# Moving the layer-norm inverse square root chain (both stages) from the GpSimd engine to the Vector engine

A Trainium2 kernel in raw Bass, reviewed for correctness before it was run.

## The reference

~~~python
import numpy as np
import jax
import jax.numpy as jnp
def _softmax(x, axis=-1):
    return jax.nn.softmax(x, axis=axis)
def _gelu(x):
    return jax.nn.gelu(x, approximate=True)
def _silu(x):
    return jax.nn.silu(x)
def _sigmoid(x):
    return jax.nn.sigmoid(x)
def _layernorm(x, axis=-1, eps=1e-05):
    m = jnp.mean(x, axis=axis, keepdims=True)
    v = jnp.var(x, axis=axis, keepdims=True)
    return (x - m) / jnp.sqrt(v + eps)
def _scatter_add(tgt, idx, src, axis=0):
    return tgt.at[idx].add(src)
def _segment_sum(src, seg, n):
    return jax.ops.segment_sum(src, seg, n)
kernel_name = 'mk_flamingo_gated_d1_seqx_r2_279a30'
def setup_inputs(seed: int=0):
    np.random.seed(seed)
    _w = jnp.asarray
    def _rec_inputs():
        import jax
        import jax.numpy as jnp
        _rk = jax.random.key(seed)
        x = -0.0002928 + 1 * jax.random.normal(jax.random.fold_in(_rk, 1), (8, 512, 512), jnp.float32)
        _lenS = 512 - jax.random.randint(jax.random.fold_in(_rk, 7), (8,), 0, max(1, 512 // 4) + 1, jnp.int32)
        _lenS2 = 512 - jax.random.randint(jax.random.fold_in(_rk, 8), (8,), 0, max(1, 512 // 4) + 1, jnp.int32)
        _ctx_1024P = jax.random.normal(jax.random.fold_in(_rk, 11), (8, 16, 512), jnp.float32)
        _ctx_1024c = jax.random.dirichlet(jax.random.fold_in(_rk, 511), 0.3 * jnp.ones((16,), jnp.float32), (8, 512))
        _ctx_1024t = jnp.einsum('bsk,bkd->bsd', _ctx_1024c, _ctx_1024P)
        _ctx_1024t = _ctx_1024t * jax.lax.rsqrt(jnp.mean(jnp.square(_ctx_1024t)) + 1e-12) * 0.953939
        ctx_1024 = -1.39393e-06 + 0.999914 * (_ctx_1024t + 0.3 * jax.random.normal(jax.random.fold_in(_rk, 611), (8, 512, 512), jnp.float32))
        _validS = jnp.arange(512)[None, :] < _lenS[:, None]
        _validS2 = jnp.arange(512)[None, :] < _lenS2[:, None]
        _causal = jnp.tril(jnp.ones((512, 512), dtype=bool))
        mask_SxS2_bk1 = jnp.broadcast_to(_validS2[0:1, :], (512, 512))
        _g = jax.random.normal(jax.random.fold_in(_rk, 9001), (2, 1), jnp.float32)
        _g = jnp.sign(_g) * jnp.maximum(jnp.abs(_g), 1.0) + (_g == 0) * 1.0
        g_xattn = _g[0]
        g_ffn = _g[1]
        return (x, ctx_1024, mask_SxS2_bk1, g_xattn, g_ffn)
    x, ctx_1024, mask_SxS2_bk1, g_xattn, g_ffn = _rec_inputs()
    def _L0_xattn_setup():
        import jax, jax.numpy as jnp
        import numpy as np
        EMBED_DIM = 512
        NUM_HEADS = 16
        HEAD_DIM = EMBED_DIM // NUM_HEADS
        key = jax.random.key(seed)
        ks = jax.random.split(key, 12)
        B, S, D = (2, 1024, EMBED_DIM)
        sc = 1.0 / np.sqrt(D)
        inp = {'query': jax.random.normal(ks[0], (B, S, D), jnp.float32), 'key': jax.random.normal(ks[1], (B, S, D), jnp.float32), 'value': jax.random.normal(ks[2], (B, S, D), jnp.float32), 'attn_mask': jnp.triu(jnp.ones((S, S), dtype=bool), k=1), 'q_w': jax.random.normal(ks[3], (D, D), jnp.float32) * sc, 'q_b': jnp.zeros((D,), jnp.float32), 'k_w': jax.random.normal(ks[4], (D, D), jnp.float32) * sc, 'k_b': jnp.zeros((D,), jnp.float32), 'v_w': jax.random.normal(ks[5], (D, D), jnp.float32) * sc, 'v_b': jnp.zeros((D,), jnp.float32), 'o_w': jax.random.normal(ks[6], (D, D), jnp.float32) * sc, 'o_b': jnp.zeros((D,), jnp.float32)}
        return inp
    _L0_xattn_all = _L0_xattn_setup()
    _L0_xattn_in = {k: v for k, v in _L0_xattn_all.items() if k in ('q_w', 'q_b', 'k_w', 'k_b', 'v_w', 'v_b', 'o_w', 'o_b')}
    del _L0_xattn_all
    def _L0_ffn_setup():
        import jax, jax.numpy as jnp
        import numpy as np
        DIM = 512
        def _reference_tuple_inner(x, W_r, W_k, W_v, mu_r, mu_k):
            B, T, C = x.shape
            x_prev = jnp.concatenate([jnp.zeros((B, 1, C), x.dtype), x[:, :-1, :]], axis=1)
            xr = mu_r * x + (1.0 - mu_r) * x_prev
            xk = mu_k * x + (1.0 - mu_k) * x_prev
            r = jax.nn.sigmoid(jnp.einsum('btc,dc->btd', xr, W_r))
            k = jnp.einsum('btc,dc->btd', xk, W_k)
            k_act = jnp.square(jax.nn.relu(k))
            out = r * jnp.einsum('btc,dc->btd', k_act, W_v)
            new_state = x[:, -1, :]
            return (out, new_state)
        key = jax.random.key(seed)
        ks = jax.random.split(key, 6)
        B, T, C = (8, 1024, DIM)
        x = jax.random.normal(ks[0], (B, T, C), dtype=jnp.float32)
        s = 1.0 / np.sqrt(C)
        W_r = jax.random.uniform(ks[1], (C, C), jnp.float32, -s, s)
        W_k = jax.random.uniform(ks[2], (C, C), jnp.float32, -s, s)
        W_v = jax.random.uniform(ks[3], (C, C), jnp.float32, -s, s)
        mu_r = jax.random.uniform(ks[4], (C,), jnp.float32)
        mu_k = jax.random.uniform(ks[5], (C,), jnp.float32)
        return {'x': x, 'W_r': W_r, 'W_k': W_k, 'W_v': W_v, 'mu_r': mu_r, 'mu_k': mu_k}
    _L0_ffn_all = _L0_ffn_setup()
    _L0_ffn_in = {k: v for k, v in _L0_ffn_all.items() if k in ('W_r', 'W_k', 'W_v', 'mu_r', 'mu_k')}
    del _L0_ffn_all
    return {'x': x, 'ctx_1024': ctx_1024, 'mask_SxS2_bk1': mask_SxS2_bk1, 'g_xattn': g_xattn, 'g_ffn': g_ffn, 'L0_xattn_q_w': _L0_xattn_in['q_w'], 'L0_xattn_q_b': _L0_xattn_in['q_b'], 'L0_xattn_k_w': _L0_xattn_in['k_w'], 'L0_xattn_k_b': _L0_xattn_in['k_b'], 'L0_xattn_v_w': _L0_xattn_in['v_w'], 'L0_xattn_v_b': _L0_xattn_in['v_b'], 'L0_xattn_o_w': _L0_xattn_in['o_w'], 'L0_xattn_o_b': _L0_xattn_in['o_b'], 'L0_ffn_W_r': _L0_ffn_in['W_r'], 'L0_ffn_W_k': _L0_ffn_in['W_k'], 'L0_ffn_W_v': _L0_ffn_in['W_v'], 'L0_ffn_mu_r': _L0_ffn_in['mu_r'], 'L0_ffn_mu_k': _L0_ffn_in['mu_k']}
def reference(x, ctx_1024, mask_SxS2_bk1, g_xattn, g_ffn, L0_xattn_q_w, L0_xattn_q_b, L0_xattn_k_w, L0_xattn_k_b, L0_xattn_v_w, L0_xattn_v_b, L0_xattn_o_w, L0_xattn_o_b, L0_ffn_W_r, L0_ffn_W_k, L0_ffn_W_v, L0_ffn_mu_r, L0_ffn_mu_k):
    import jax
    import jax.numpy as jnp
    def _L0_xattn_ref(query, key, value, attn_mask, q_w, q_b, k_w, k_b, v_w, v_b, o_w, o_b):
        import jax, jax.numpy as jnp
        import numpy as np
        EMBED_DIM = 512
        NUM_HEADS = 16
        HEAD_DIM = EMBED_DIM // NUM_HEADS
        B, S, D = query.shape
        H, hd = (NUM_HEADS, HEAD_DIM)
        def proj(x, w, b):
            y = jnp.einsum('bsd,ed->bse', x, w) + b
            return y.reshape(B, S, H, hd).transpose(0, 2, 1, 3)
        Q = proj(query, q_w, q_b)
        K = proj(key, k_w, k_b)
        V = proj(value, v_w, v_b)
        scores = jnp.einsum('bhqd,bhkd->bhqk', Q, K) / jnp.sqrt(jnp.float32(hd))
        scores = jnp.where(attn_mask, jnp.float32(-1000000000.0), scores)
        attn = jax.nn.softmax(scores, axis=-1)
        ctx = jnp.einsum('bhqk,bhkd->bhqd', attn, V)
        ctx = ctx.transpose(0, 2, 1, 3).reshape(B, S, D)
        out = jnp.einsum('bsd,ed->bse', ctx, o_w) + o_b
        return out
    def _L0_ffn_ref(x, W_r, W_k, W_v, mu_r, mu_k):
        import jax, jax.numpy as jnp
        import numpy as np
        DIM = 512
        def _reference_tuple_inner(x, W_r, W_k, W_v, mu_r, mu_k):
            B, T, C = x.shape
            x_prev = jnp.concatenate([jnp.zeros((B, 1, C), x.dtype), x[:, :-1, :]], axis=1)
            xr = mu_r * x + (1.0 - mu_r) * x_prev
            xk = mu_k * x + (1.0 - mu_k) * x_prev
            r = jax.nn.sigmoid(jnp.einsum('btc,dc->btd', xr, W_r))
            k = jnp.einsum('btc,dc->btd', xk, W_k)
            k_act = jnp.square(jax.nn.relu(k))
            out = r * jnp.einsum('btc,dc->btd', k_act, W_v)
            new_state = x[:, -1, :]
            return (out, new_state)
        return _reference_tuple_inner(x, W_r, W_k, W_v, mu_r, mu_k)[0]
    x = x + jnp.tanh(g_xattn[0]) * _L0_xattn_ref(_layernorm(x, axis=-1), ctx_1024, ctx_1024, mask_SxS2_bk1, L0_xattn_q_w, L0_xattn_q_b, L0_xattn_k_w, L0_xattn_k_b, L0_xattn_v_w, L0_xattn_v_b, L0_xattn_o_w, L0_xattn_o_b)
    x = x + jnp.tanh(g_ffn[0]) * _L0_ffn_ref(_layernorm(x, axis=-1), L0_ffn_W_r, L0_ffn_W_k, L0_ffn_W_v, L0_ffn_mu_r, L0_ffn_mu_k)
    return x
_drawn_inputs = setup_inputs
def setup_inputs(seed=0):
    import zlib
    import numpy as np
    out = dict(_drawn_inputs(seed))
    spreads = {'L0_xattn_q_b': (0.0, 0.505),
     'L0_xattn_k_b': (0.0, 0.8),
     'L0_xattn_v_b': (0.0, 0.1),
     'L0_xattn_o_b': (0.0, 0.1)}
    factors = {'L0_ffn_W_r': 3.332, 'L0_ffn_mu_r': 7.588}
    for name, (base, spread) in spreads.items():
        noise = np.random.default_rng([zlib.crc32(name.encode()), seed]).standard_normal(out[name].shape)
        drawn = base * np.exp(spread * noise) if base else spread * noise
        out[name] = jnp.asarray(drawn.astype(out[name].dtype))
    for name, factor in factors.items():
        out[name] = (out[name] * factor).astype(out[name].dtype)
    return out
~~~

## The kernel before

This version passed the check below.

Parts that the change does not touch are left out, as marked.

~~~python
from contextlib import ExitStack
import concourse.bass as bass
from concourse import mybir
F32 = mybir.dt.float32
F32R = mybir.dt.float32r
BF16 = mybir.dt.bfloat16
U8 = mybir.dt.uint8
I32 = mybir.dt.int32
ALU = mybir.AluOpType
ACT = mybir.ActivationFunctionType
P = 128
B, S, D = 8, 512, 512
NH, HD = 16, 32
CH = D // P
TT = S // P
GH = P // HD
GROUPS = NH // GH
TILES = GH * TT
EPS = 1e-5
SCALE = 1.0 / float(HD) ** 0.5
MASKED = 2.0 ** 100
RSQRT_MAGIC = float(0x5F3759DF)
NEWTON = 3
TERMS = 3
END = TILES + 1
def parts(kind, n, *steps):
    return {step: [(kind, n, part, len(steps))] for part, step in enumerate(steps)}
PE_SIDE = [
# ... lines 29 to 36 left out
def out_side(lag, r_step):
    table = [{} for _ in range(GROUPS)]
    for c in range(GROUPS):
        for step, items in PE_SIDE[c].items():
            for kind, n, part, of in items:
                if part == of - 1:
                    at = step + 1 + (lag if kind != "V" else 0)
                    table[c].setdefault(at if at < TILES else END, []).append((kind, n))
        table[c][r_step] = [("R", (c - 1) % GROUPS)] + table[c].get(r_step, [])
    return table
STATS_STEPS = (8, 10, 12, 14)
HI_STEP, LO_STEP = 1, 2
HI_SIDE, LO_SIDE = out_side(0, HI_STEP), out_side(1, LO_STEP)
EARLY = LO_STEP + 1
C_ITEMS, T_ITEMS = [("C", n) for n in range(CH)], [("T", n) for n in range(TT)]
PROLOGUE = C_ITEMS + [("K", 0)] + T_ITEMS + [("Q", 0), ("V", 0), ("V", 1), ("Q", 1)]
NEXT_BATCH = C_ITEMS + T_ITEMS + [("Q", 4), ("K", 4), ("V", 0), ("V", 1), ("Q", 5)]
ORDER = [item for c in range(GROUPS) for item in
         [i[:2] for step in range(END) for i in PE_SIDE[c].get(step, []) if i[2] == 0] + [("R", c)]]
ORDER_LAST = [item for item in ORDER if item not in NEXT_BATCH]
SIDE_BANKS = 3
SIDE_PER_BATCH = len(ORDER)
MM_PER_BATCH, MM_PROLOGUE = (len([i for i in items if i[0] != "C"]) for items in (ORDER, PROLOGUE))
HI_PER_BATCH, HI_PROLOGUE = (len([i for i in items if i[0] != "V"]) for items in (ORDER, PROLOGUE))
assert SIDE_PER_BATCH % SIDE_BANKS == 0
SM_RING, P_RING, S_BANKS = 4, 4, 2
HEAD = 1
DMA_HEAD = 16
STACK_DMAS = 3
UNIT = 256
UM = UNIT // P
SPLIT_W2 = ((2, END), (3, 3), (3, 10), (3, END))
FIRST_CONTEXT = (3, 1)
FIRST_O = (3, 4, 5, 6, 7, 8)
FIRST_RESIDUAL = (3, 9)
FIRST_NORM = (3, 15)
def build(nc, x, ctxT, mask, g_xattn, g_ffn, wq, bq, wk, bk, wv, bv, wo, bo, wr, wkk, wvv, mur, muk, ident_d, out,
# ... lines 74 to 77 left out
    def sem(name):
        return keep.enter_context(nc.semaphore(name))
    def sb(stack, name, shape, dt=F32):
        return stack.enter_context(nc.sbuf_tensor(name, shape, dt))
    with keep:
        banks = [keep.enter_context(nc.psum_tensor(f"bank{i}", [P, 512], F32)) for i in range(8)]
# ... lines 84 to 93 left out
        stats2 = sb(keep, "stats2", [P, UM, 6])
        mv2 = sb(keep, "mv2", [P, UM, 2])
        var_eps2 = sb(keep, "var_eps2", [P, UM])
        newton2 = sb(keep, "newton2", [P, UM])
        rstd2 = sb(keep, "rstd2", [P, UM])
        w1_hi = [sb(stage1, f"w{n}_hi", [P, CH, D], F32R) for n in "qkv"]
        w1_lo = [sb(stage1, f"w{n}_lo", [P, CH, D], F32R) for n in "qkv"]
# ... lines 101 to 117 left out
        stats = sb(stage1, "stats", [P, TT, 6])
        mv = sb(stage1, "mv", [P, TT, 2])
        var_eps = sb(stage1, "var_eps", [P, TT])
        newton = sb(stage1, "newton", [P, TT])
        rstd = sb(stage1, "rstd", [P, TT])
        mask_u8 = probs[:].rearrange("p r k -> p (r k)").bitcast(U8)[:, 0:TT * S].rearrange("p (t k) -> p t k", t=TT)
        stage1.close()
# ... lines 125 to 138 left out
        relu = sb(stage2, "relu", [P, UM, D])
        kact = sb(stage2, "kact", [P, UM, D])
        kact_hi = sb(stage2, "kact_hi", [P, CH, UNIT], F32R)
        kact_lo = sb(stage2, "kact_lo", [P, CH, UNIT], F32R)
        recept = sb(stage2, "recept", [P, UM, D])
        o_sb = sb(stage2, "o_sb", [P, 2, UM, D])
        stage2.close()
        s_bank, pt_bank, pv_bank, side_bank = banks[0:2], banks[2:4], banks[4], banks[5:8]
        k_bank, r_bank, v_bank, o_bank = banks[0:2], banks[2:4], (banks[4], banks[7]), banks[5:7]
        small_ld, bias_ld, bv_ld = sem("small_ld"), sem("bias_ld"), sem("bv_ld")
        unused = sem("unused")
        ident_ld = sem("ident_ld")
        mask_ld = sem("mask_ld")
        w_ld = [sem(f"w_ld{n}") for n in range(3)]
        consts = sem("consts")
        mask_done = sem("mask_done")
        w_hi_done, w_lo_done = sem("w_hi_done"), sem("w_lo_done")
        x_ld, c_ld = sem("x_ld"), sem("c_ld")
        bn_done, mv_done, pool_chain, xhat_done = sem("bn_done"), sem("mv_done"), sem("pool_chain"), sem("xhat_done")
        side_mm, side_hi, side_done = sem("side_mm"), sem("side_hi"), sem("side_done")
        stacked = [[sem(f"{n}_stacked_head{j}") for j in range(GH)] for n in "qk"]
        s_mm, s_min, p_exp, p_tr = sem("s_mm"), sem("s_min"), sem("p_exp"), sem("p_tr")
        pt_out = [sem("pt_out_dve"), sem("pt_out_act")]
        rden_calc, rden_ready = sem("rden_calc"), sem("rden_ready")
        ctx_st = [sem("ctx_st0"), sem("ctx_st1")]
        w2_ld = [sem("w2_ld0"), sem("w2_ld1")]
        w2_hi_done, w2_lo_done = sem("w2_hi_done"), [sem(f"w2_lo_done{n}") for n in range(4)]
        c2_ld, x2_ld = [sem("c2_ld0"), sem("c2_ld1")], [sem("x2_ld0"), sem("x2_ld1")]
        c2_hi, c2_lo, xb_done = sem("c2_hi"), sem("c2_lo"), sem("xb_done")
        o_mm, x1_done, bn2_done, mv2_done = sem("o_mm"), sem("x1_done"), sem("bn2_done"), sem("mv2_done")
        pool_chain2, xh_done, t_mm, xT_done, carry_done = (
            sem("pool_chain2"), sem("xh_done"), sem("t_mm"), sem("xT_done"), sem("carry_done"))
        diff_done, mix_done, mixhi_done, mixlo_done = sem("diff_done"), [sem("mixk"), sem("mixr")], [
            sem("mixk_hi"), sem("mixr_hi")], [sem("mixk_lo"), sem("mixr_lo")]
        k_mm, r_mm, v_mm = sem("k_mm"), sem("r_mm"), sem("v_mm")
        relu_done, kact_done, kacthi_done, kactlo_done, recept_done = (
            sem("relu_done"), sem("kact_done"), sem("kacthi_done"), sem("kactlo_done"), sem("recept_done"))
        y_done, o_done = sem("y_done"), sem("o_done")
        out_st = [sem("out_st0"), sem("out_st1")]
        def side_no(b, item):
            if b is None:
                return PROLOGUE.index(item)
            order = ORDER_LAST if isinstance(b, int) and b == B - 1 else ORDER
            return b * SIDE_PER_BATCH + len(PROLOGUE) + order.index(item)
        def side_bank_of(b, item):
            if b is None:
                return side_bank[PROLOGUE.index(item) % SIDE_BANKS]
            order = ORDER_LAST if isinstance(b, int) and b == B - 1 else ORDER
            return side_bank[(len(PROLOGUE) + order.index(item)) % SIDE_BANKS]
        def mm_no(b, item):
            order = PROLOGUE if b is None else ORDER_LAST if isinstance(b, int) and b == B - 1 else ORDER
            at = [i for i in order if i[0] != "C"].index(item)
            return at if b is None else b * MM_PER_BATCH + MM_PROLOGUE + at
        def hi_no(b, item):
            if b is None:
                return [i for i in PROLOGUE if i[0] != "V"].index(item)
            order = [i for i in (ORDER_LAST if isinstance(b, int) and b == B - 1 else ORDER) if i[0] != "V"]
            return b * HI_PER_BATCH + HI_PROLOGUE + order.index(item)
        def done(number):
            return number + 1 + SIDE_BANKS
        def listed(table, b, c, step):
            return [i for i in table[c].get(step, []) if not (is_last(b) and i[:2] in NEXT_BATCH)
                    and not (c == 0 and i[:2] == ("R", GROUPS - 1))]
        def previous_r(b, c):
            return done(side_no(b, ("R", c - 1))) if c else b * SIDE_PER_BATCH + len(PROLOGUE) + SIDE_BANKS
        def is_last(b):
            return isinstance(b, int) and b == B - 1
        def tile_no(b, c, i):
            return b * (GROUPS * TILES) + (c * TILES + i)
# ... lines 208 to 210 left out
        def blocks(bank):
            return bank[:].rearrange("p (a t) -> p a t", a=TT)
        def apart(engine):
            engine.sem_inc(unused, 1)
        CHAIN = 3 + 4 * NEWTON
        block = keep.enter_context(nc.Block())
        @block.sync
        def _(sp):
# ... lines 219 to 246 left out
            def q_hi_count(b, n):
                return b * HI_PER_BATCH + HI_PROLOGUE if n == 1 else hi_no(b, ("Q", n)) + 1
            def q_lo_count(b, n):
                return done(b * SIDE_PER_BATCH + len(PROLOGUE) - 1) if n == 1 else done(side_no(b, ("Q", n)))
            def stack_q(b, n, heads):
                sp.wait_ge(side_hi, q_hi_count(b, n))
                apart(sp)
                stack_rows("Q", n, (0, 1), qk_hi[0], heads)
                sp.wait_ge(side_done, q_lo_count(b, n))
                apart(sp)
                stack_rows("Q", n, (2,), qk_lo[0], heads)
            def stack_k(b, n, heads):
                sp.wait_ge(side_done, done(side_no(b, ("K", n))))
                apart(sp)
                for j in heads:
                    stack_rows("K", n, (0, 2), qk_hi[1], (j,))
                    stack_rows("K", n, (1,), qk_lo[1], (j,))
            def stack_group(b, n):
                first = GH if n == GROUPS - 1 else GH - 1
                stack_q(b, n, range(first))
                stack_k(b, n, (0,))
                if first < GH:
                    stack_q(b, n, (first,))
                stack_k(b, n, range(1, GH))
            stack_k(None, 0, range(GH))
            for j in range(GH):
                stack_q(None, 0, (j,))
            def load_unit(b, h):
                sp.dma_start(c_raw[:, h], ctx_dram[bass.ds(b * D, D), :].rearrange("(a p) t -> p a t", p=P)[
# ... lines 276 to 283 left out
            def store_context(b, c):
                sp.wait_ge(side_done, done(side_no(b, ("R", c))))
                apart(sp)
                sp.dma_start(ctx_dram[bass.ds(b * D + c * P, P), :], ctx_sb[:, c % 2, :]).then_inc(ctx_st[c % 2], 16)
            def batch(b):
                for c in range(GROUPS):
                    if c == 0 and not is_last(b):
                        sp.wait_ge(side_done, done(b * SIDE_PER_BATCH + len(PROLOGUE) - 1))
                        apart(sp)
# ... lines 293 to 336 left out
        def _(pe):
# ... lines 338 to 347 left out
            def side(b, kind, n, part, of):
# ... lines 349 to 354 left out
                if part == 0 and ((kind, n) in (("Q", 0), ("Q", 4), ("K", 0), ("K", 4)) or kind == "V" and n < 2):
                    pe.wait_ge(side_done, done(side_no(b, ("T", TT - 1) if kind == "Q" else ("C", CH - 1))))
                if kind == "T":
                    pe.wait_ge(xhat_done, (0 if b is None else b + 1) * TT + n + 1)
                    for a in range(CH):
                        mm = nc.tensor.transpose(bank[:, a * P:(a + 1) * P], x_rows[:, n, a * P:(a + 1) * P], ident[:])
# ... lines 361 to 446 left out
            def transposes(b, h):
# ... lines 448 to 452 left out
                for m in range(UM):
                    pe.wait_ge(xh_done, u * UM + m + 1)
                    for a in range(CH):
                        mm = nc.tensor.transpose(k_bank[m][:, a * P:(a + 1) * P], xh[:, m, a * P:(a + 1) * P], ident[:])
                    mm.then_inc(t_mm, 1)
            with pe.Fori(0, B - 1) as b:
                batch(b)
# ... lines 460 to 510 left out
        def _(act):
            def split_w(n):
                act.wait_ge(w_ld[n], 16)
                nc.scalar.mul(w1_hi[n][:], pT[:, n], -SCALE if n == 0 else 1.0).then_inc(w_hi_done, 1)
            def side(b, kind, n):
                item = (kind, n)
# ... lines 517 to 519 left out
                if kind in "QK" and not (b is None and n == 0):
                    for copied in stacked["QK".index(kind)]:
                        act.wait_ge(copied, ((0 if b is None else b * GROUPS) + n) * STACK_DMAS * 16)
                if kind == "R":
                    act.wait_ge(ctx_st[n % 2], (b * 2 + n // 2) * 16 + DMA_HEAD)
                if kind == "C":
                    if n == 0:
                        act.wait_ge(c_ld, (0 if b is None else b + 1) * 16 + 16)
                        if b is not None:
                            act.wait_ge(side_mm, mm_no(b, ("K", GROUPS - 1)) + 1)
# ... lines 530 to 555 left out
            for kind, n in PROLOGUE:
# ... lines 557 to 563 left out
                if (kind, n) == ("Q", 0):
                    act.wait_ge(consts, 1)
                side(None, kind, n)
                if (kind, n) == ("Q", 0):
                    act.wait_ge(small_ld, 16 * 5)
                    nc.scalar.activation(tg[:], gates[:], ACT.Tanh).then_inc(consts, 1)
            def tile_step(b, c, i):
                for kind, n in listed(HI_SIDE, b, c, i):
                    side(b, kind, n)
                if not (is_last(b) and c == GROUPS - 1 and i + 1 >= TILES):
                    exp(b, c, i + 1)
                if i % 2:
                    probs_out(b, c, i)
            def early_steps(b):
                for i in range(EARLY):
                    tile_step(b, 0, i)
                    if i == HI_STEP and not isinstance(b, int):
                        side(b - 1, "R", GROUPS - 1)
            def batch(b):
                for c in range(GROUPS):
                    for i in range(EARLY if c == 0 else 0, TILES):
                        tile_step(b, c, i)
                        if is_last(b) and (c, i) in SPLIT_W2:
# ... lines 587 to 593 left out
                    if is_last(b) and c == GROUPS - 1:
                        context_hi(0, 1)
                if not is_last(b):
                    early_steps(b + 1)
            def split_w2(n):
                act.wait_ge(w2_ld[n % 2], 16 * (n // 2 + 1))
                nc.scalar.copy(w2_hi[n][:], w2_raw[:, n % 2]).then_inc(w2_hi_done, 1)
            def context_hi(b, h):
                act.wait_ge(c2_ld[h], b * 16 + 16)
                if isinstance(b, int) and b + h == 0:
                    for copied in (*stacked[0], *stacked[1]):
                        act.wait_ge(copied, B * GROUPS * STACK_DMAS * 16)
# ... lines 606 to 611 left out
            def xT_out(b, h):
                u = b * 2 + h
                if h == 1:
                    act.wait_ge(xT_done, u * UM)
                    nc.scalar.copy(xT[:, 1, :, 0:1], xT[:, 0, :, UNIT:UNIT + 1]).then_inc(carry_done, 1)
                for m in range(UM):
                    act.wait_ge(t_mm, u * UM + m + 1)
                    nc.scalar.copy(xT[:, h, :, 1 + m * P:1 + (m + 1) * P], blocks(k_bank[m])).then_inc(xT_done, 1)
            xT_out(0, 0)
            side(B - 1, "R", GROUPS - 1)
# ... lines 622 to 624 left out
            def step2(b, h):
# ... lines 626 to 631 left out
                nc.scalar.copy(kact_hi[:].rearrange("p a t -> p (a t)"),
                               kact[:].rearrange("p m d -> p (m d)")).then_inc(kacthi_done, 1)
                if not is_last(b):
                    context_hi(b + 1, h)
                act.wait_ge(y_done, u * UM + HEAD)
                for m in range(UM):
                    act.wait_ge(r_mm, u * UM + m + 1)
                    nc.scalar.activation(recept[:, m], r_bank[m][:], ACT.Sigmoid).then_inc(recept_done, 1)
                if not (h and is_last(b)):
                    nb, nh = (b, 1) if h == 0 else (b + 1, 0)
                    xT_out(nb, nh)
                    mixed_hi(nb, nh, 0)
                    mixed_hi(nb, nh, 1)
            mixed_hi(0, 0, 0)
            mixed_hi(0, 0, 1)
            with act.Fori(0, B - 1) as b:
                step2(b, 0)
                step2(b, 1)
            step2(B - 1, 0)
            step2(B - 1, 1)
        @block.vector
        def _(dve):
            def split_w(n):
                dve.wait_ge(w_hi_done, 1 + (1, 0, 2).index(n))
                nc.vector.scalar_tensor_tensor(out=w1_lo[n][:], in0=pT[:, n], scalar=-SCALE if n == 0 else 1.0,
                                               in1=w1_hi[n][:], op0=ALU.mult, op1=ALU.subtract).then_inc(w_lo_done, 1)
            def row_stats(b, t):
                if t == 0:
                    dve.wait_ge(x_ld, b * 16 + 16)
                    dve.wait_ge(mv_done, b * TT)
                nc.vector.bn_stats(stats[:, t, :], x_rows[:, t, :]).then_inc(bn_done, 1)
            def mean_and_variance(b):
                dve.wait_ge(xhat_done, b * TT)
                for t in range(TT):
                    dve.wait_ge(bn_done, b * TT + t + 1)
                    apart(dve)
                    nc.vector.bn_aggr(mv[:, t, :], stats[:, t, :]).then_inc(mv_done, 1)
            def side(b, kind, n):
                item = (kind, n)
                bank = side_bank_of(b, item)
                if kind == "V":
                    dve.wait_ge(side_mm, mm_no(b, item) + 1)
                    cols = slice(n // 2 * UNIT, (n // 2 + 1) * UNIT)
                    nc.vector.tensor_tensor(v_sb[:, 2 * (n % 2):2 * (n % 2) + 2, cols],
                                            bank[:].rearrange("p (k e) -> p k e", k=2),
                                            bv_row[:, None, cols].to_broadcast([P, 2, UNIT]), ALU.add).then_inc(side_done, 1)
                    return
                dve.wait_ge(side_hi, hi_no(b, item) + 1)
                if kind == "C":
                    nc.vector.tensor_tensor(act_lo[1][:, n, :], cT_raw[:, n, :], act_hi[1][:, n, :],
                                            ALU.subtract).then_inc(side_done, 1)
                if kind == "T":
                    t = slice(n * P, (n + 1) * P)
                    nc.vector.tensor_tensor(act_lo[0][:, :, t], blocks(bank), act_hi[0][:, :, t],
                                            ALU.subtract).then_inc(side_done, 1)
                if kind in "QK":
                    which = "QK".index(kind)
                    bias = (bq_neg, bk_col)[which][:, n % 4:n % 4 + 1]
                    nc.vector.scalar_tensor_tensor(out=qk_lo[which][:], in0=bank[:], scalar=bias, in1=qk_hi[which][:],
                                                   op0=ALU.add, op1=ALU.subtract).then_inc(side_done, 1)
                if kind == "R":
                    nc.vector.tensor_tensor(ctx_sb[:, n % 2, :], pv_bank[:], ctx_sb[:, n % 2, :],
                                            ALU.mult).then_inc(side_done, 1)
            def mask_and_min(b, c, i):
                _, _, q = where(c, i)
                k = i % TILES
                dve.wait_ge(s_mm, tile_no(b, c, i) + 1 + HEAD)
                dve.wait_ge(p_exp, tile_no(b, c, i) + 1)
                apart(dve)
                nc.vector.tensor_tensor_reduce(neg_s[:, i % SM_RING, :], s_bank[i % S_BANKS][:], mask_big[:, q, :], 1.0,
                                               3e38, ALU.add, ALU.min, negmax[:, k:k + 1]).then_inc(s_min, 1)
            def probs_out(b, c, i):
                _, j, q = where(c, i)
                dve.wait_ge(p_tr, tile_no(b, c, i) + 1 + P_RING)
                nc.vector.tensor_copy(pT[:, j, :, q * P:(q + 1) * P], blocks(pt_bank[i % 2])).then_inc(pt_out[0], 1)
            def reciprocals(b, c):
                g = b * GROUPS + c
                dve.wait_ge(p_exp, (g + 1) * TILES + SM_RING)
                dve.wait_ge(rden_ready, g + HEAD)
                nc.vector.reciprocal(rden[:], den[:, c % 2, :]).then_inc(rden_calc, 1)
                dve.wait_ge(rden_calc, g + 1)
                src = rden[:].rearrange("p (j q) -> p q j", j=GH)[:, :, :, None].to_broadcast([P, TT, GH, HD])
                nc.vector.tensor_copy(rden_rep[:], src).then_inc(rden_ready, 1)
            for t in range(TT):
                row_stats(0, t)
            mean_and_variance(0)
            split_w(1)
            for kind, n in PROLOGUE:
                if kind == "K":
                    dve.wait_ge(pool_chain, CHAIN)
                    for t in range(TT):
                        nc.vector.tensor_scalar(x_rows[:, t, :], x_rows[:, t, :], mv[:, t, 0:1], rstd[:, t:t + 1],
                                                ALU.subtract, ALU.mult).then_inc(xhat_done, 1)
                    split_w(0)
                if (kind, n) == ("Q", 1):
                    dve.wait_ge(mask_done, 1)
                    mask_and_min(0, 0, 0)
                    mask_and_min(0, 0, 1)
                if (kind, n) == ("Q", 0):
                    split_w(2)
                    dve.wait_ge(consts, 1)
                side(None, kind, n)
                if (kind, n) == ("Q", 0):
                    dve.wait_ge(mask_ld, 16)
                    nc.vector.tensor_scalar(mask_big[:], mask_u8, MASKED, None, ALU.mult).then_inc(mask_done, 1)
                    dve.wait_ge(bv_ld, 16)
            dve.wait_ge(consts, 2)
            nc.vector.tensor_scalar(tgbo[:], tgbo[:], tg[:, 0:1], None, ALU.mult).then_inc(consts, 1)
            def tile_step(b, c, i):
                for kind, n in listed(LO_SIDE, b, c, i):
                    side(b, kind, n)
                if not (is_last(b) and c == GROUPS - 1 and i + 2 >= TILES):
                    mask_and_min(b, c, i + 2)
                if i % 2 == 0:
                    probs_out(b, c, i)
            def early_steps(b):
                for i in range(EARLY):
                    tile_step(b, 0, i)
                    if i == LO_STEP and not isinstance(b, int):
                        side(b - 1, "R", GROUPS - 1)
            def batch(b):
                for c in range(GROUPS):
                    for i in range(EARLY if c == 0 else 0, TILES):
                        tile_step(b, c, i)
                        if c == 0 and i in STATS_STEPS and not is_last(b):
                            row_stats(b + 1, STATS_STEPS.index(i))
                            if i == STATS_STEPS[-1]:
# ... lines 759 to 766 left out
                    if is_last(b) and c == GROUPS - 2:
                        dve.wait_ge(w2_hi_done, 1)
                        nc.vector.tensor_tensor(w2_lo[0][:], w2_raw[:, 0], w2_hi[0][:],
                                                ALU.subtract).then_inc(w2_lo_done[0], 1)
                    if is_last(b) and c == GROUPS - 1:
                        context_lo(0, 1)
                    for kind, n in listed(LO_SIDE, b, c, END):
                        side(b, kind, n)
                if not is_last(b):
                    early_steps(b + 1)
            def context_lo(b, h):
                dve.wait_ge(c2_hi, b * 2 + h + 1)
                nc.vector.tensor_tensor(c_lo[:], c_raw[:, h], c_hi[:], ALU.subtract).then_inc(c2_lo, 1)
            def residual1(b, h):
                u = b * 2 + h
                dve.wait_ge(xb_done, u + 1)
                if isinstance(b, int) and b + h == 0:
                    dve.wait_ge(consts, 3)
                if not (isinstance(b, int) and b == 0):
                    dve.wait_ge(o_done, u - 1 + HEAD)
                for m in range(UM):
                    dve.wait_ge(o_mm, u * UM + m + 1)
                    nc.vector.scalar_tensor_tensor(out=x1[:, h, m], in0=o_bank[m][:], scalar=tg[:, 0:1],
                                                   in1=x_in[:, h, m], op0=ALU.mult, op1=ALU.add).then_inc(x1_done, 1)
                dve.wait_ge(mv2_done, u * UM)
                dve.wait_ge(xh_done, u * UM)
                for m in range(UM):
                    dve.wait_ge(x1_done, u * UM + m + 1)
                    nc.vector.bn_stats(stats2[:, m, :], x1[:, h, m]).then_inc(bn2_done, 1)
                for m in range(UM):
                    dve.wait_ge(bn2_done, u * UM + m + 1)
                    apart(dve)
                    nc.vector.bn_aggr(mv2[:, m, :], stats2[:, m, :]).then_inc(mv2_done, 1)
            def normalise2(b, h):
                u = b * 2 + h
                dve.wait_ge(pool_chain2, (u + 1) * CHAIN)
                dve.wait_ge(t_mm, u * UM)
                for m in range(UM):
                    nc.vector.tensor_scalar(xh[:, m], x1[:, h, m], mv2[:, m, 0:1], rstd2[:, m:m + 1],
                                            ALU.subtract, ALU.mult).then_inc(xh_done, 1)
            early_steps(0)
            with dve.Fori(0, B - 1) as b:
                batch(b)
            batch(B - 1)
            def difference(b, h):
                u = b * 2 + h
                dve.wait_ge(xT_done, (u + 1) * UM)
                if h == 1:
                    dve.wait_ge(carry_done, b + 1)
                dve.wait_ge(mix_done[1], u * CH)
                nc.vector.tensor_tensor(diff[:], xT[:, h, :, 1:1 + UNIT], xT[:, h, :, 0:UNIT],
                                        ALU.subtract).then_inc(diff_done, 1)
                dve.wait_ge(diff_done, u + 1)
            def mixed(b, h, n):
                dve.wait_ge(mixlo_done[n], b * 2 + h)
                for a in range(CH):
                    nc.vector.scalar_tensor_tensor(out=mix[n][:, a], in0=diff[:, a],
                                                   scalar=(muk_col, mur_col)[n][:, a:a + 1],
                                                   in1=xT[:, h, a, 0:UNIT], op0=ALU.mult,
                                                   op1=ALU.add).then_inc(mix_done[n], 1)
            def mixed_lo(b, h, n):
                dve.wait_ge(mixhi_done[n], b * 2 + h + 1)
                nc.vector.tensor_tensor(mix_lo[n][:], mix[n][:], mix_hi[n][:], ALU.subtract).then_inc(mixlo_done[n], 1)
            def step2(b, h):
                u = b * 2 + h
                more = not (h and is_last(b))
                nb, nh = (b, 1) if h == 0 else (b + 1, 0)
                if more:
                    residual1(nb, nh)
                mixed_lo(b, h, 1)
                dve.wait_ge(kactlo_done, u + HEAD)
                for m in range(UM):
                    dve.wait_ge(relu_done, u * UM + m + 1)
                    nc.vector.scalar_tensor_tensor(out=kact[:, m], in0=k_bank[m][:], scalar=0.0, in1=relu[:, m],
                                                   op0=ALU.max, op1=ALU.mult).then_inc(kact_done, 1)
                dve.wait_ge(kacthi_done, u + 1)
                nc.vector.tensor_tensor(kact_lo[:].rearrange("p a t -> p (a t)"), kact[:].rearrange("p m d -> p (m d)"),
                                        kact_hi[:].rearrange("p a t -> p (a t)"), ALU.subtract).then_inc(kactlo_done, 1)
                if more:
                    normalise2(nb, nh)
                if not is_last(b):
                    context_lo(b + 1, h)
                if more:
# ... lines 850 to 854 left out
                for m in range(UM):
                    dve.wait_ge(v_mm, u * UM + m + 1)
                    dve.wait_ge(recept_done, u * UM + m + 1 + HEAD)
                    nc.vector.scalar_tensor_tensor(out=o_sb[:, h, m], in0=v_bank[m][:], scalar=tg[:, 1:2],
                                                   in1=recept[:, m], op0=ALU.mult, op1=ALU.mult).then_inc(y_done, 1)
            nc.vector.memset(xT[:, 0, :, 0:1], 0.0).then_inc(mask_done, 1)
            dve.wait_ge(mask_done, 2)
            difference(0, 0)
            mixed(0, 0, 0)
            side(B - 1, "R", GROUPS - 1)
            mixed(0, 0, 1)
            mixed_lo(0, 0, 0)
            with dve.Fori(0, B - 1) as b:
                step2(b, 0)
                step2(b, 1)
            step2(B - 1, 0)
            step2(B - 1, 1)
        @block.gpsimd
        def _(pool):
            for ring, length in ((side_done, SIDE_BANKS), (s_min, S_BANKS), (p_exp, SM_RING), (p_tr, P_RING)):
                pool.sem_inc(ring, length)
            for signal in (s_mm, *pt_out, rden_ready, kact_done, y_done, recept_done, kactlo_done, o_done):
                pool.sem_inc(signal, HEAD)
            for signal in (*ctx_st, *out_st):
                pool.sem_inc(signal, DMA_HEAD)
            def inverse_root(base, sem_, var, ve, y, t):
                n = [0]
                def link(ins):
                    n[0] += 1
                    ins.then_inc(sem_, 1)
                    pool.wait_ge(sem_, base + n[0])
                    apart(pool)
                link(nc.gpsimd.tensor_scalar(ve, var, EPS, None, ALU.add))
                link(nc.gpsimd.tensor_scalar(t.bitcast(I32), ve.bitcast(I32), -0.5, RSQRT_MAGIC, ALU.mult, ALU.add))
                link(nc.gpsimd.tensor_copy(y, t))
                for _ in range(NEWTON):
                    link(nc.gpsimd.tensor_tensor(t, y, y, ALU.mult))
                    link(nc.gpsimd.tensor_tensor(t, t, ve, ALU.mult))
                    link(nc.gpsimd.tensor_scalar(t, t, -0.5, 1.5, ALU.mult, ALU.add))
                    link(nc.gpsimd.tensor_tensor(y, y, t, ALU.mult))
            def normalise(b):
                pool.wait_ge(mv_done, (b + 1) * TT)
                apart(pool)
                inverse_root(b * CHAIN, pool_chain, mv[:, :, 1], var_eps[:], rstd[:], newton[:])
                if isinstance(b, int):
                    return
                for t in range(TT):
                    nc.gpsimd.tensor_scalar(x_rows[:, t, :], x_rows[:, t, :], mv[:, t, 0:1], rstd[:, t:t + 1],
                                            ALU.subtract, ALU.mult).then_inc(xhat_done, 1)
            normalise(0)
            with pool.Fori(0, B - 1) as b:
                normalise(b + 1)
            def add_bias(b, h):
                pool.wait_ge(x2_ld[h], b * 16 + 16)
                nc.gpsimd.tensor_tensor(x_in[:, h], x_in[:, h], tgbo[:, None, :].to_broadcast([P, UM, D]),
                                        ALU.add).then_inc(xb_done, 1)
            def inverse_root2(b, h):
                u = b * 2 + h
                pool.wait_ge(mv2_done, (u + 1) * UM)
                apart(pool)
                inverse_root(u * CHAIN, pool_chain2, mv2[:, :, 1], var_eps2[:], rstd2[:], newton2[:])
            def step2(b, h):
                u = b * 2 + h
                if not (h and is_last(b)):
                    inverse_root2(*((b, 1) if h == 0 else (b + 1, 0)))
                if not is_last(b):
                    add_bias(b + 1, h)
                pool.wait_ge(y_done, (u + 1) * UM + HEAD)
                nc.gpsimd.tensor_tensor(o_sb[:, h], o_sb[:, h], x1[:, h], ALU.add).then_inc(o_done, 1)
            def split_w2(n):
                pool.wait_ge(w2_hi_done, n + 1)
                nc.gpsimd.tensor_tensor(w2_lo[n][:], w2_raw[:, n % 2], w2_hi[n][:], ALU.subtract).then_inc(w2_lo_done[n], 1)
            pool.wait_ge(consts, 3)
            add_bias(0, 0)
            split_w2(1)
            inverse_root2(0, 0)
            split_w2(2)
            add_bias(0, 1)
            split_w2(3)
            with pool.Fori(0, B - 1) as b:
                step2(b, 0)
                step2(b, 1)
            step2(B - 1, 0)
            step2(B - 1, 1)
def kernel(x, ctx_1024, mask_SxS2_bk1, g_xattn, g_ffn, L0_xattn_q_w, L0_xattn_q_b, L0_xattn_k_w, L0_xattn_k_b,
           L0_xattn_v_w, L0_xattn_v_b, L0_xattn_o_w, L0_xattn_o_b, L0_ffn_W_r, L0_ffn_W_k, L0_ffn_W_v, L0_ffn_mu_r,
           L0_ffn_mu_k):
    import numpy as np
    import concourse.bacc as bacc
    from concourse.bass_utils import run_bass_kernel_spmd
    def turned(w):
        return np.ascontiguousarray(np.asarray(w).T)
    def columns(v):
        return np.ascontiguousarray(np.asarray(v).reshape(CH, P).T)
# ... lines 949 to 964 left out
    args = [nc.dram_tensor(name, a.shape, mybir.dt.from_np(a.dtype), kind="ExternalInput").ap()
            for name, a in arrays.items()]
    out = nc.dram_tensor("out", (B * S, D), F32, kind="ExternalOutput").ap()
    ctx_dram = nc.dram_tensor("ctx_dram", (B * D, S), F32, kind="Internal").ap()
# ... lines 969 to 972 left out
~~~

## The change

The reciprocal standard deviation of both layer norms was computed by a 15-instruction Newton chain on GpSimd, between statistics made on the Vector engine and normalising that needs the result. The change runs the same chain on the Vector engine, straight after the `bn_aggr` instructions that feed it. That removes a cross-engine round trip from the first batch and each stage-2 unit. The two chain semaphores are renamed `rstd_chain` and `rstd_chain2`; GpSimd keeps the in-loop normalising of `x_rows`, the bias add, the weight splits and the output add.

~~~diff
--- before.py
+++ after.py
@@ -153,9 +153,9 @@
         consts = sem("consts")
         mask_done = sem("mask_done")
         w_hi_done, w_lo_done = sem("w_hi_done"), sem("w_lo_done")
         x_ld, c_ld = sem("x_ld"), sem("c_ld")
-        bn_done, mv_done, pool_chain, xhat_done = sem("bn_done"), sem("mv_done"), sem("pool_chain"), sem("xhat_done")
+        bn_done, mv_done, rstd_chain, xhat_done = sem("bn_done"), sem("mv_done"), sem("rstd_chain"), sem("xhat_done")
         side_mm, side_hi, side_done = sem("side_mm"), sem("side_hi"), sem("side_done")
         stacked = [[sem(f"{n}_stacked_head{j}") for j in range(GH)] for n in "qk"]
         s_mm, s_min, p_exp, p_tr = sem("s_mm"), sem("s_min"), sem("p_exp"), sem("p_tr")
         pt_out = [sem("pt_out_dve"), sem("pt_out_act")]
@@ -165,10 +165,10 @@
         w2_hi_done, w2_lo_done = sem("w2_hi_done"), [sem(f"w2_lo_done{n}") for n in range(4)]
         c2_ld, x2_ld = [sem("c2_ld0"), sem("c2_ld1")], [sem("x2_ld0"), sem("x2_ld1")]
         c2_hi, c2_lo, xb_done = sem("c2_hi"), sem("c2_lo"), sem("xb_done")
         o_mm, x1_done, bn2_done, mv2_done = sem("o_mm"), sem("x1_done"), sem("bn2_done"), sem("mv2_done")
-        pool_chain2, xh_done, t_mm, xT_done, carry_done = (
-            sem("pool_chain2"), sem("xh_done"), sem("t_mm"), sem("xT_done"), sem("carry_done"))
+        rstd_chain2, xh_done, t_mm, xT_done, carry_done = (
+            sem("rstd_chain2"), sem("xh_done"), sem("t_mm"), sem("xT_done"), sem("carry_done"))
         diff_done, mix_done, mixhi_done, mixlo_done = sem("diff_done"), [sem("mixk"), sem("mixr")], [
             sem("mixk_hi"), sem("mixr_hi")], [sem("mixk_lo"), sem("mixr_lo")]
         k_mm, r_mm, v_mm = sem("k_mm"), sem("r_mm"), sem("v_mm")
         relu_done, kact_done, kacthi_done, kactlo_done, recept_done = (
@@ -650,8 +650,23 @@
             step2(B - 1, 0)
             step2(B - 1, 1)
         @block.vector
         def _(dve):
+            def inverse_root(base, sem_, var, ve, y, t):
+                n = [0]
+                def link(ins):
+                    n[0] += 1
+                    ins.then_inc(sem_, 1)
+                    dve.wait_ge(sem_, base + n[0])
+                    apart(dve)
+                link(nc.vector.tensor_scalar(ve, var, EPS, None, ALU.add))
+                link(nc.vector.tensor_scalar(t.bitcast(I32), ve.bitcast(I32), -0.5, RSQRT_MAGIC, ALU.mult, ALU.add))
+                link(nc.vector.tensor_copy(y, t))
+                for _ in range(NEWTON):
+                    link(nc.vector.tensor_tensor(t, y, y, ALU.mult))
+                    link(nc.vector.tensor_tensor(t, t, ve, ALU.mult))
+                    link(nc.vector.tensor_scalar(t, t, -0.5, 1.5, ALU.mult, ALU.add))
+                    link(nc.vector.tensor_tensor(y, y, t, ALU.mult))
             def split_w(n):
                 dve.wait_ge(w_hi_done, 1 + (1, 0, 2).index(n))
                 nc.vector.scalar_tensor_tensor(out=w1_lo[n][:], in0=pT[:, n], scalar=-SCALE if n == 0 else 1.0,
                                                in1=w1_hi[n][:], op0=ALU.mult, op1=ALU.subtract).then_inc(w_lo_done, 1)
@@ -665,8 +680,11 @@
                 for t in range(TT):
                     dve.wait_ge(bn_done, b * TT + t + 1)
                     apart(dve)
                     nc.vector.bn_aggr(mv[:, t, :], stats[:, t, :]).then_inc(mv_done, 1)
+                dve.wait_ge(mv_done, b * TT + TT)
+                apart(dve)
+                inverse_root(b * CHAIN, rstd_chain, mv[:, :, 1], var_eps[:], rstd[:], newton[:])
             def side(b, kind, n):
                 item = (kind, n)
                 bank = side_bank_of(b, item)
                 if kind == "V":
@@ -717,9 +735,9 @@
             mean_and_variance(0)
             split_w(1)
             for kind, n in PROLOGUE:
                 if kind == "K":
-                    dve.wait_ge(pool_chain, CHAIN)
+                    dve.wait_ge(rstd_chain, CHAIN)
                     for t in range(TT):
                         nc.vector.tensor_scalar(x_rows[:, t, :], x_rows[:, t, :], mv[:, t, 0:1], rstd[:, t:t + 1],
                                                 ALU.subtract, ALU.mult).then_inc(xhat_done, 1)
                     split_w(0)
@@ -796,11 +814,14 @@
                 for m in range(UM):
                     dve.wait_ge(bn2_done, u * UM + m + 1)
                     apart(dve)
                     nc.vector.bn_aggr(mv2[:, m, :], stats2[:, m, :]).then_inc(mv2_done, 1)
+                dve.wait_ge(mv2_done, u * UM + UM)
+                apart(dve)
+                inverse_root(u * CHAIN, rstd_chain2, mv2[:, :, 1], var_eps2[:], rstd2[:], newton2[:])
             def normalise2(b, h):
                 u = b * 2 + h
-                dve.wait_ge(pool_chain2, (u + 1) * CHAIN)
+                dve.wait_ge(rstd_chain2, (u + 1) * CHAIN)
                 dve.wait_ge(t_mm, u * UM)
                 for m in range(UM):
                     nc.vector.tensor_scalar(xh[:, m], x1[:, h, m], mv2[:, m, 0:1], rstd2[:, m:m + 1],
                                             ALU.subtract, ALU.mult).then_inc(xh_done, 1)
@@ -876,48 +897,22 @@
             for signal in (s_mm, *pt_out, rden_ready, kact_done, y_done, recept_done, kactlo_done, o_done):
                 pool.sem_inc(signal, HEAD)
             for signal in (*ctx_st, *out_st):
                 pool.sem_inc(signal, DMA_HEAD)
-            def inverse_root(base, sem_, var, ve, y, t):
-                n = [0]
-                def link(ins):
-                    n[0] += 1
-                    ins.then_inc(sem_, 1)
-                    pool.wait_ge(sem_, base + n[0])
-                    apart(pool)
-                link(nc.gpsimd.tensor_scalar(ve, var, EPS, None, ALU.add))
-                link(nc.gpsimd.tensor_scalar(t.bitcast(I32), ve.bitcast(I32), -0.5, RSQRT_MAGIC, ALU.mult, ALU.add))
-                link(nc.gpsimd.tensor_copy(y, t))
-                for _ in range(NEWTON):
-                    link(nc.gpsimd.tensor_tensor(t, y, y, ALU.mult))
-                    link(nc.gpsimd.tensor_tensor(t, t, ve, ALU.mult))
-                    link(nc.gpsimd.tensor_scalar(t, t, -0.5, 1.5, ALU.mult, ALU.add))
-                    link(nc.gpsimd.tensor_tensor(y, y, t, ALU.mult))
             def normalise(b):
-                pool.wait_ge(mv_done, (b + 1) * TT)
+                pool.wait_ge(rstd_chain, (b + 1) * CHAIN)
                 apart(pool)
-                inverse_root(b * CHAIN, pool_chain, mv[:, :, 1], var_eps[:], rstd[:], newton[:])
-                if isinstance(b, int):
-                    return
                 for t in range(TT):
                     nc.gpsimd.tensor_scalar(x_rows[:, t, :], x_rows[:, t, :], mv[:, t, 0:1], rstd[:, t:t + 1],
                                             ALU.subtract, ALU.mult).then_inc(xhat_done, 1)
-            normalise(0)
             with pool.Fori(0, B - 1) as b:
                 normalise(b + 1)
             def add_bias(b, h):
                 pool.wait_ge(x2_ld[h], b * 16 + 16)
                 nc.gpsimd.tensor_tensor(x_in[:, h], x_in[:, h], tgbo[:, None, :].to_broadcast([P, UM, D]),
                                         ALU.add).then_inc(xb_done, 1)
-            def inverse_root2(b, h):
-                u = b * 2 + h
-                pool.wait_ge(mv2_done, (u + 1) * UM)
-                apart(pool)
-                inverse_root(u * CHAIN, pool_chain2, mv2[:, :, 1], var_eps2[:], rstd2[:], newton2[:])
             def step2(b, h):
                 u = b * 2 + h
-                if not (h and is_last(b)):
-                    inverse_root2(*((b, 1) if h == 0 else (b + 1, 0)))
                 if not is_last(b):
                     add_bias(b + 1, h)
                 pool.wait_ge(y_done, (u + 1) * UM + HEAD)
                 nc.gpsimd.tensor_tensor(o_sb[:, h], o_sb[:, h], x1[:, h], ALU.add).then_inc(o_done, 1)
@@ -926,9 +921,8 @@
                 nc.gpsimd.tensor_tensor(w2_lo[n][:], w2_raw[:, n % 2], w2_hi[n][:], ALU.subtract).then_inc(w2_lo_done[n], 1)
             pool.wait_ge(consts, 3)
             add_bias(0, 0)
             split_w2(1)
-            inverse_root2(0, 0)
             split_w2(2)
             add_bias(0, 1)
             split_w2(3)
             with pool.Fori(0, B - 1) as b:
~~~

## The check

The check is the build for the chip, then a run in the instruction-level simulator with its race detector on. The run must end, and the outputs must be finite and agree with the reference within bounds. The ways it can end:

A. it passes
B. a data race: two accesses to the same memory (SBUF, PSUM or DRAM) that nothing orders, a PSUM bank conflict among them
C. a semaphore race: a wait that different increments can meet, or an increment or clear that is not ordered with a wait and can change what the wait sees
D. deadlock or hang: instructions wait on each other for ever, whether the build finds the cycle, the simulator stops, or the run times out
E. NaN or inf turns up in an output or on the way
F. wrong values: finite, but they differ from the reference by more than the check allows
G. a read of memory that was never written or still holds another tile's data, or an access out of bounds
H. the build refuses the kernel: no space, an operand or instruction that the hardware rules do not allow, or a check of the builder such as low-precision accumulation
I. the chip stops the program with an error

## The review, before the run

**Chain counts.** `CHAIN = 3 + 4 * NEWTON` is 15, and `inverse_root` makes 3 + 3·4 = 15 links, each adding one. Stage 1 uses base `b * CHAIN` for b = 0..7 and ends at 120. Stage 2 uses `u * CHAIN` for u = 0..15 and ends at 240. Only the Vector engine increments either semaphore, so no wait can be met by a foreign increment.

**Read-after-write inside the chain.** Each link is followed by `dve.wait_ge(sem_, base + n[0])` and `apart(dve)`. The first link reads `mv[:, :, 1]` after `dve.wait_ge(mv_done, b * TT + TT)`. Stage 2 has the matching wait, `u * UM + UM`. No link depends on program order alone.

**`rstd`, `mv` written again while GpSimd reads them.** `mean_and_variance(b)` opens with `dve.wait_ge(xhat_done, b * TT)`. All four normalisations of the previous batch have therefore finished before `bn_aggr` and the chain write. GpSimd waits for `rstd_chain >= (b + 1) * CHAIN`, and by then the Vector engine has itself waited for `bn_done` and `mv_done`. So `mv`, `rstd` and the in-place write of `x_rows` are ordered transitively.

**First batch.** Dropping `normalise(0)` is right, since that call only ran the chain and returned. The prologue normalises on the Vector engine after `dve.wait_ge(rstd_chain, CHAIN)`. The GpSimd loop starts at batch 1 and waits for 30.

**`rstd2`, `mv2`, `var_eps2`, `newton2`.** `residual1` waits `xh_done >= u * UM` before the new `bn_aggr`, so the earlier `normalise2` is done with `mv2` and `rstd2`. The scratch tensors now have one engine as sole user. All of these live in `keep`, so stage overlays do not touch them.

**Order lost on GpSimd.** This needs the most care, because `inverse_root2` also made GpSimd wait on `mv2_done`.
- In `step2`, the add into `o_sb` reads `x1` after `y_done >= (u + 1) * UM + HEAD`. The Vector engine issues those increments after the next `residual1`, which waits for `x1_done`, so everything `mv2_done` used to imply still holds there.
- `add_bias(b + 1, h)` may now run earlier. It still waits for `x2_ld[h]`, and the load has to be ordered after the old read of `x_in` by its own issuer. `xb_done` has one incrementer and only rises.
- `split_w2(2)` no longer follows `mv2_done >= 2`. It writes `w2_lo[2]`, which may overlay stage-1 memory. It still waits for `w2_hi_done >= 3`, from ScalarE at (3, 10). By then ScalarE has waited for `s_min` of tile 11, made by the Vector engine at step 9, and, through it, for the PE scores. `context_hi` has also waited for every stacking DMA. What is lost is only `residual1(0, 0)`, whose operands are stage-2 or kept tensors. A collision would need a stage-1 buffer whose last use falls in that narrow window.
- `split_w2(3)` waits for the ScalarE split at the end of group 3, later than `residual1` at (3, 9).

**Deadlock.** GpSimd only loses waits, apart from exchanging `mv_done` for `rstd_chain`. The new Vector waits are on its own earlier instructions. `residual1` for unit u+1 needs `add_bias` of that unit, which GpSimd issues in step u−1 before that step's `y_done` wait. `add_bias(0, 0)` still precedes everything else in stage 2.

**Build.** `tensor_scalar`, `tensor_tensor`, `tensor_copy` with these shapes are ordinary Vector operations, and `CHAIN` is in scope. Register-based wait values already fill this engine's loops. All operands start at partition 0, so no quadrant hazard arises.

**Numerics.** The magic-constant step reads int32 bits as numbers and computes in fp32. The Trainium skill's page on VectorE perf modes says integers are exact only below 2^24. Rounding near 1.07e9 and 1.6e9 moves the seed by about 100 units in 2^23, which three Newton steps remove. The result stays near 1.07e9 and fits int32.

**Least trusted:** the earlier write of `w2_lo[2]`, because the overlay lines are not shown.

Chances: A 89%, B 4%, C 1%, D 1.5%, E 0.5%, F 1.5%, G 0.5%, H 1.5%, I 0.5%.
Forecast: A.

## The result

The version failed with a semaphore race.

~~~text
SemaphoreRace: DVE (I-4425) waits for semaphore $130 s_mm >= 2, which can be met by Pool (I-6053) (incremented it to 1), PE (I-683) (incremented it to 2) and also by PE (I-683) (incremented it to 2), PE (I-685) (incremented it to 3): on hardware the wait may pass after either.
~~~

## The repair

A later version passed the same check. Against the failing version:

~~~diff
--- before.py
+++ after.py
@@ -140,19 +140,19 @@
         kact = sb(stage2, "kact", [P, UM, D])
         kact_hi = sb(stage2, "kact_hi", [P, CH, UNIT], F32R)
         kact_lo = sb(stage2, "kact_lo", [P, CH, UNIT], F32R)
         recept = sb(stage2, "recept", [P, UM, D])
         o_sb = sb(stage2, "o_sb", [P, 2, UM, D])
         stage2.close()
         s_bank, pt_bank, pv_bank, side_bank = banks[0:2], banks[2:4], banks[4], banks[5:8]
         k_bank, r_bank, v_bank, o_bank = banks[0:2], banks[2:4], (banks[4], banks[7]), banks[5:7]
         small_ld, bias_ld, bv_ld = sem("small_ld"), sem("bias_ld"), sem("bv_ld")
-        unused = sem("unused")
+        unused, counters_set = sem("unused"), sem("counters_set")
         ident_ld = sem("ident_ld")
         mask_ld = sem("mask_ld")
         w_ld = [sem(f"w_ld{n}") for n in range(3)]
         consts = sem("consts")
         mask_done = sem("mask_done")
         w_hi_done, w_lo_done = sem("w_hi_done"), sem("w_lo_done")
         x_ld, c_ld = sem("x_ld"), sem("c_ld")
         bn_done, mv_done, rstd_chain, xhat_done = sem("bn_done"), sem("mv_done"), sem("rstd_chain"), sem("xhat_done")
         side_mm, side_hi, side_done = sem("side_mm"), sem("side_hi"), sem("side_done")
@@ -724,18 +724,19 @@
                 nc.vector.tensor_copy(pT[:, j, :, q * P:(q + 1) * P], blocks(pt_bank[i % 2])).then_inc(pt_out[0], 1)
             def reciprocals(b, c):
                 g = b * GROUPS + c
                 dve.wait_ge(p_exp, (g + 1) * TILES + SM_RING)
                 dve.wait_ge(rden_ready, g + HEAD)
                 nc.vector.reciprocal(rden[:], den[:, c % 2, :]).then_inc(rden_calc, 1)
                 dve.wait_ge(rden_calc, g + 1)
                 src = rden[:].rearrange("p (j q) -> p q j", j=GH)[:, :, :, None].to_broadcast([P, TT, GH, HD])
                 nc.vector.tensor_copy(rden_rep[:], src).then_inc(rden_ready, 1)
+            dve.wait_ge(counters_set, 1)
             for t in range(TT):
                 row_stats(0, t)
             mean_and_variance(0)
             split_w(1)
             for kind, n in PROLOGUE:
                 if kind == "K":
                     dve.wait_ge(rstd_chain, CHAIN)
                     for t in range(TT):
                         nc.vector.tensor_scalar(x_rows[:, t, :], x_rows[:, t, :], mv[:, t, 0:1], rstd[:, t:t + 1],
@@ -892,18 +893,19 @@
             step2(B - 1, 1)
         @block.gpsimd
         def _(pool):
             for ring, length in ((side_done, SIDE_BANKS), (s_min, S_BANKS), (p_exp, SM_RING), (p_tr, P_RING)):
                 pool.sem_inc(ring, length)
             for signal in (s_mm, *pt_out, rden_ready, kact_done, y_done, recept_done, kactlo_done, o_done):
                 pool.sem_inc(signal, HEAD)
             for signal in (*ctx_st, *out_st):
                 pool.sem_inc(signal, DMA_HEAD)
+            pool.sem_inc(counters_set, 1)
             def normalise(b):
                 pool.wait_ge(rstd_chain, (b + 1) * CHAIN)
                 apart(pool)
                 for t in range(TT):
                     nc.gpsimd.tensor_scalar(x_rows[:, t, :], x_rows[:, t, :], mv[:, t, 0:1], rstd[:, t:t + 1],
                                             ALU.subtract, ALU.mult).then_inc(xhat_done, 1)
             with pool.Fori(0, B - 1) as b:
                 normalise(b + 1)
             def add_bias(b, h):
~~~

## Which parts matter

Each of these was run through the same check:

- only the part of the repair at lines 149 to 149 (from `unused = sem("unused")`) of the failing version: failed with a semaphore race, as before
- the repair without its part at lines 733 to 733 (from `for t in range(TT):`) of the failing version: failed with a semaphore race, as before
- the repair without its part at lines 901 to 901 (from `def normalise(b):`) of the failing version: deadlocked ("DeadlockException: Deadlock detected! / simulate(): machine quiescent with 10 timeline(s) still parked — deadlock: /   core 0 I-3260: parked on SemWait { wait: SyncWait { sync_type: semaphore, id: 120, ant_name: Some("side_mm"), wait_mode: sem_ge_imm, wait_value: Some(1), wait_reg: None }, receive_overhead_ns: 8 }")

## Why

**The fault.** Some counters do not start at zero. GpSimd raises them at the top of its block, and `s_mm` is one: `for signal in (s_mm, *pt_out, rden_ready, ...): pool.sem_inc(signal, HEAD)` with `HEAD = 1`. The waits include that offset. `mask_and_min` says `dve.wait_ge(s_mm, tile_no(b, c, i) + 1 + HEAD)`. Only tile 0, `mask_and_min(0, 0, 0)` in the Vector prologue, gives 0 + 1 + 1 = 2, the value in the message.

That 2 is meant to be GpSimd's preset plus the score matmul of tile 0. It is sure to mean that when the preset is ordered before the wait.

**What ordered them before.** GpSimd made its presets in program order, then ran `normalise(0)`, whose 15 links raised `pool_chain`. The Vector engine stopped at `dve.wait_ge(pool_chain, CHAIN)` when its prologue reached `("K", 0)`. The `s_mm` wait comes later, just before `side` for `("Q", 1)`. The chain therefore also carried the news that all presets were in, although nothing about it says so.

**What the change removed.** The chain now runs on the Vector engine, and `dve.wait_ge(rstd_chain, CHAIN)` is met by that engine's own increments. `normalise(0)` is gone, and GpSimd's first `xhat_done` increments belong to batch 1. In the lines shown, no GpSimd signal that follows the `s_mm` preset reaches the Vector engine before its `s_mm` wait. A wait on the `side_done` preset would not do, because GpSimd makes that preset earlier than the one on `s_mm`.

So 2 can be reached in two ways, as the tool lists them: GpSimd's increment with PE I-683, or PE I-683 with PE I-685. With `S_BANKS = 2` score banks, it fits that PE finishes two tiles before the Vector engine frees one; PE's own wait is in lines left out.

**The repair.** It adds the semaphore `counters_set`, `pool.sem_inc(counters_set, 1)` after the last preset, and `dve.wait_ge(counters_set, 1)` before the first `row_stats`. Every later Vector wait, and whatever follows from a Vector signal, now comes after the presets. This restores a real order and does not merely silence the check.

The runs show that the Vector wait and the GpSimd increment are both needed; the declaration only gives them their name:
- The declaration alone leaves the race.
- Without the Vector wait the race remains, because an increment nobody waits for orders nothing.
- Without the GpSimd increment the kernel deadlocks. The Vector engine's wait stands ahead of all its work, and the increment it needs would stand after GpSimd's presets but is absent. The Vector engine then never adds the four `("C", n)` counts to `side_done`. PE needs `done(3)` = 7 there before the `("K", 0)` matmuls, so `side_mm` stays at 0. That fits the printed timeline parked on `side_mm` >= 1; its engine is not named.

The Newton arithmetic, the `rstd_chain` counts and the whole stage-2 move are kept by the repair and have nothing to do with the failure.

**Not settled.** The tool names one wait. Whether waits on the other preset counters were also ambiguous in the failing version is not shown.

## On a chip

For the wait the tool names, the code suggests no harm: both sets of increments include PE I-683, so tile 0's scores would be there, and a late preset only delays a wait on a counter that never falls. GpSimd's presets wait for nothing, so they would still arrive. This rests on the visible code alone; the other preset counters and a chip run are not shown.

## The review in hindsight

The step that went wrong is: "Dropping `normalise(0)` is right, since that call only ran the chain and returned." The call stays dropped in the passing version; what failed is the reason given, which assumed that the call's only product was `rstd`. It did not ask what else the `pool_chain` increments told the Vector engine.

The section "Order lost on GpSimd" followed only the waits that GpSimd gave up. The opposite direction, the Vector engine's lost wait on GpSimd, was never followed. The review checked that the renamed chain semaphores have a single incrementer. It did not list the semaphores that GpSimd presets, and it gave C 1%.

The visible code was enough to raise the doubt, though a wait in the lines left out could have carried another order. The preset loop includes `s_mm`, and `mask_and_min` waits for `tile_no(b, c, i) + 1 + HEAD`. Looking for what puts the preset before `mask_and_min(0, 0, 0)` leads back to `dve.wait_ge(pool_chain, CHAIN)`, the line that the change turned into a wait of the Vector engine on itself.

The place the review trusted least, the earlier write of `w2_lo[2]`, needed no repair: the passing version leaves `split_w2(2)` where the change put it.

## What to carry to other kernels

When work moves from engine X to engine Y, a wait of Y on X for that work becomes a wait of Y on itself. List everything X did before the old signal, semaphore presets included, and find what still orders each of those for Y. For a counter that one engine presets and another counts up, check what orders the preset before each engine's first wait on it, and whether the other increments alone could reach the waited value; a dedicated signal after the last preset, with a wait on it ahead of the consumer's work, gave that order here.
